# A change to a kernel

A Trainium2 kernel in raw Bass. Each change is traced through the code before it is run; then its result is given, and at the end why.

## The kernel

This version passes the check below. Parts that the changes do not touch are left out, as marked.

~~~python
from contextlib import ExitStack
import numpy as np
import concourse.bass as bass
from concourse import mybir
from concourse.alu_op_type import AluOpType as ALU
ACT = mybir.ActivationFunctionType
AX_X = mybir.AxisListType.X
F32 = mybir.dt.float32
F16 = mybir.dt.float16
I32 = mybir.dt.int32
P = 128
L = 512
T = L // P
D = 128
H = 16
HD = D // H
R = 32
HG = P // R
G = H // HG
WINDOW = 64
MASKED = -1.0e30
NO_MIN = 3.0e38
NV = HD + 1
VW = H * NV + R - NV
I0 = 352
I1 = 344
E = 4
NE = E + 1
# ... lines 29 to 31 left out
BX = T * D // FP4
NT = I0 // FP4
BH = T * I0 // FP4
BW = (6 * D + I0) // FP4
HALF_STEP = 1.5 * 2.0 ** 22
EPS = 1e-5
SC = float(HD) ** -0.25
NQKV1 = 3 * D + E
STEPS = [(g, i) for g in range(G) for i in range(T)]
NS = len(STEPS)
SLOTS = NS * HG
BLOCKS_TO = [sum(i + 1 for _, i in STEPS[:n]) for n in range(NS + 1)]
NBLK = BLOCKS_TO[NS]
RING_AT = [0, 512, 1536, 3072]
NPB = 4
NLIN = 6
ATT = SLOTS
L1 = 2 * SLOTS
# ... lines 50 to 52 left out
HID_AMAX, HID_STEP, HID_SCALED = (18, 19, 34, 35), 36, (38, 39, 40, 41)
HID_MAGIC, HID_ADD, HID_SUB, HID_MUL = (48, 50, 52, 54), (56, 58, 60, 62), (57, 59, 61, 63), (64, 66, 68, 70)
TURN_H, FUTURE_V, FUTURE_Y = (ATT + 11, ATT + 13, ATT + 13, ATT + 15), ATT + 61, ATT + 63
WO, WO_LAST, ADD_X1 = (L1 + 7, L1 + 8, L1 + 9, L1 + 11), L1 + 12, L1 + 13
TURN_X1, QKV1 = L1 + 19, L1 + 20
ROPE1 = (1, 1, 3, 3)
KV, TURN_Q32 = (L1 + 29, L1 + 29, L1 + 31), L1 + 30
STACK1 = (L1 + 31, L1 + 35, L1 + 41, L1 + 45)
LIN = [L1 + (33, 35, 37, 41, 43, 45, 49, 51)[v // 2] for v in range(H)]
INTRA = (L1 + 37, L1 + 42, L1 + 46, L1 + 53)
TOT, TURN_O1 = (L1 + 55, L1 + 57, L1 + 59, L1 + 61), L1 + 63
ROUTER = L1 + 31
GATE1 = [L1 + p for p in (25, 28, 31, 33, 35, 37, 40, 42, 44, 47, 49, 52, 54, 57, 60)]
DOWN1 = [GATE1[3 * e + 2] + 4 for e in range(NE - 1)] + [L1 + 65]
TURNS = (("x", (TURN_X,)), ("xq", (TURN_XQ,)), ("stack0", STACK0), ("hid", TURN_H), ("xn1", (TURN_X1,)),
         ("stack1", STACK1), ("q32", (TURN_Q32,)), ("intra", INTRA), ("o1", (TURN_O1,)))
EXTRAS = (("fx", (FUTURE_X,)), ("fv", (FUTURE_V,)), ("fy", (FUTURE_Y,)), ("kv", KV), ("lin", LIN), ("tot", TOT))
def at(table, p):
    return [(name, k) for name, places in table for k, place in enumerate(places) if place == p]
class Signal:
    def __init__(self, sem, per):
        self.sem, self.per = sem, per
    def at(self, b, k):
        return b * self.per + k
class Schedule:
    def __init__(self, nb):
        self.nb = nb
        self.turn, self.score, self.g_ps, self.g_taken = {}, {}, {}, {}
        self.units, taken = [], [0, 0]
        def gate_ticket(key, k):
            self.g_ps[key], self.g_taken[key] = len(self.g_ps), taken[k]
            taken[k] += 1
# ... lines 85 to 108 left out
        self.unit = {key: n for n, key in enumerate(self.units)}
    def has(self, b):
        return 0 <= b < self.nb
    def slots(self):
        for f in range(-1, self.nb + 2):
            for s in range(SLOTS if f <= self.nb else 8):
                yield f, s
    def beside(self, f, s):
        return [(b, SLOTS * (f - b + 1) + s) for b in range(f - 2, f + 2) if self.has(b)]
    def blocks(self, f, s):
        b, m = divmod(NS * f + s // HG - 2, NS)
        if s % 2 or not self.has(b):
            return []
        return [(b, m, k) for k in (s % HG, s % HG + 1) if k <= STEPS[m][1]]
    def blocks_before(self, f, s):
        if s % HG:
            return []
        return [blk for back in (4, 2) for blk in self.blocks(*divmod(SLOTS * f + s - back, SLOTS))]
def build(nc, x, wq, wk, wv, wo, wo_pad, bias, tau, tau_col_in, wg, wu, wd, wqkv1, wout1, eg, eu, ed,
          cos, sin, ident, tri, inv_row, inv_col, head_mask, head_of, suffix, sel, lower, out):
    NB = x.shape[0]
    plan = Schedule(NB)
    has = plan.has
    with ExitStack() as ctx:
        def sb(name, shape, dt=F32):
            return ctx.enter_context(nc.sbuf_tensor(name, shape, dt))
        def signal(name, per=1):
            return Signal(ctx.enter_context(nc.semaphore(name)), per)
# ... lines 137 to 147 left out
        bias_t = sb("bias_t", [P, 1 + H, 256])
        tau_t = sb("tau_t", [P, H])
        tau_col = sb("tau_col", [P, 1])
        tau_row = sb("tau_row", [P, T, H])
        tau_future = sb("tau_future", [P, L])
        minus_half = sb("minus_half", [P, T])
        eps_t = sb("eps_t", [P, T])
        wqkv0_t = sb("wqkv0_t", [P, 3 * D])
        wo_t = sb("wo_t", [P, D])
        wo_pad_t = sb("wo_pad_t", [P, G, D])
        wgq = sb("wgq", [P, 384])
        wuq = sb("wuq", [P, 384])
        wdq = sb("wdq", [P, 3, D])
        wqkv1_t = sb("wqkv1_t", [P, NQKV1])
        wout1_t = sb("wout1_t", [P, D])
        eg_t = sb("eg_t", [P, NE, I1])
        eu_t = sb("eu_t", [P, NE, I1])
        ed_t = sb("ed_t", [P, NE, 3, D])
        x_t = sb("x_t", [P, T, D])
        x1 = sb("x1", [P, T, D])
# ... lines 168 to 172 left out
        xq = sb("xq", [P, T * D])
        xn1 = xq[:, :].rearrange("p (t d) -> p t d", t=T)
# ... lines 175 to 191 left out
        v_future = sb("v_future", [P, T - 1, H])
        y_future = sb("y_future", [P, T - 1, D])
        hid = sb("hid", [P, T * I0])
        hqT = sb("hqT", [P, T, 3, P])
        ring = sb("ring", [P, 5120])
        neg_max = sb("neg_max", [P, 2, HG])
        row_sum = sb("row_sum", [P, 2, HG])
        row_rcp = sb("row_rcp", [P, 2, HG])
        pb = sb("pb", [P, NPB, HG * P])
        o_stack = sb("o_stack", [P, G, L])
        lin = sb("lin", [P, NLIN, T, P])
        nd = sb("nd", [P, G, L])
        elu_m = sb("elu_m", [P, 3, 2 * D])
        qT32 = sb("qT32", [P, L])
        oT = qT32
        den = sb("den", [P, 2, H])
        state = sb("state", [P, T - 1, H * NV])
        state_d = sb("state_d", [P, H * NV])
        gl = sb("gl", [P, T, E])
# ... lines 211 to 217 left out
        ps = ctx.enter_context(nc.psum_tensor("ps", [P, 8, 512], F32))
        def bank(k):
            return ps[:, k, :]
        def bank16(k):
            return ps[:, k, :].bitcast(F16)
        def score_bank(q):
            return q % 2
        def turn_bank(q):
            return 2 + q % 2
        PV, G0, G1, Y = 4, 5, 6, 7
        WEIGHT_BANKS = (PV, Y, 1)
# ... lines 229 to 240 left out
        y_out = signal("y_stored", 16)
        two = lambda name, per=1: [signal(f"{name}_{k}", per) for k in range(2)]
# ... lines 243 to 247 left out
        xn_ok = two("xn_ready", T)
# ... lines 249 to 268 left out
        s_taken = signal("scores_taken")
        t_ps = signal("turned_in_psum")
        t_taken = two("turned_taken")
        g_ps = signal("gates_in_psum")
        g_taken = two("gates_taken")
        y_ps = signal("output_in_psum", 1 + NE)
        y_taken = signal("output_taken", 1 + NE)
        pv_ps = signal("pv_in_psum", NBLK)
        os_ok = signal("o_stack_ready", G)
        exp_ok = signal("exp_with_sum", NS * HG)
        rcp_ok = signal("row_rcp_ready", NS)
        p_ok = signal("probs_scaled", NS * HG)
        tanh_ok = signal("tanh_ready")
        kvd_ok = signal("state_masked", T - 2)
        st_ok = signal("state_ready", T - 2)
        den_ok = signal("denominator_ready", T)
        dr_ok = signal("denominator_rcp", T)
        r_ok = signal("router_step", 16)
        rexp_ok = signal("router_exp")
# ... lines 288 to 291 left out
        for k, w in enumerate((wg, wu)):
            for c, (r0, n) in enumerate(CH0):
                fp4_weights.append((hid[0:n, (3 * k + c) * D:(3 * k + c + 1) * D], w[r0:r0 + n, :]))
        fp4_weights.append((hid[:, 6 * D:6 * D + I0], wd))
        inv_row_t = ring[:, 0:L]
        consts = [
            (inv_row_t, inv_row), (inv_col_t[:, :], inv_col), (head_of_t[:, :], head_of),
            (tau_t[:, :], bass.AP(tau.tensor, 0, [[0, P], [1, H]])), (tau_col[:, :], tau_col_in),
        ]
        consts_late = [(bias_t[:, 1:1 + H, 64:256], bias), (wo_t[:, :], wo), (wo_pad_t[:, :, :], wo_pad)]
        consts_layer1 = [
            (wqkv1_t[:, :], wqkv1), (tri_t[:, :], tri), (head_mask_t[:, :, :], head_mask), (lower_t[:, :, :], lower),
            (sel_t[:, :], sel.rearrange("p r c -> p (r c)")),
            (wout1_t[:, :], wout1), (eg_t[:, :, :], eg), (eu_t[:, :, :], eu),
        ]
        for c, (r0, n) in enumerate(CH1):
            consts_layer1.append((ed_t[0:n, :, c, :], ed[:, r0:r0 + n, :].rearrange("e i d -> i e d")))
        N_FIRST, N_WLOAD, N_CONST, N_LATE, N_L1 = (16 * len(v) for v in (first, fp4_weights, consts, consts_late, consts_layer1))
        def ring_of(i, r):
            w = (i + 1) * P
            return ring[:, RING_AT[i] + r * w:RING_AT[i] + (r + 1) * w]
        def block_index(b, m, k):
            return NBLK * b + BLOCKS_TO[m] + k
        def gate_out(layer, u):
            if layer == 0:
                return P, I0, hid[:, u * I0:(u + 1) * I0]
            e, c = divmod(u, 3)
            return CH1[c][1], L, h1[0:CH1[c][1], e % 2, c, :]
        def gate_out_free(eng, layer, b, u):
            if layer == 0:
                if has(b - 1):
                    eng.wait_ge(t_ps.sem, plan.turn["hid", b - 1, u] + 1)
            else:
                e, c = divmod(u, 3)
                if c == 0 and (b or e >= 2):
                    eng.wait_ge(y_ps.sem, y_ps.at(b, e) if e >= 2 else y_ps.at(b - 1, 5 + e))
        def gate_stored(layer, b, u):
            return plan.g_taken["gate", layer, b, u] + 1
        def blocks(ap):
            return ap.rearrange("p (n k) -> p n k", k=FP4)
        block = ctx.enter_context(nc.Block())
        @block.sync
        def _(sp):
            def load(b):
                sp.dma_start(x_t[:, :, :], x[bass.ds(b, 1)].rearrange("b (t p) d -> p (b t) d", p=P)).then_inc(x_in.sem, 16)
            def load_residual(b):
                sp.dma_start(x1[:, :, :], x[bass.ds(b, 1)].rearrange("b (t p) d -> p (b t) d", p=P)).then_inc(x1_in.sem, 16)
            def store(b):
                sp.wait_ge(y_taken.sem, y_taken.at(b, 1 + NE))
                sp.dma_start(out[bass.ds(b, 1)].rearrange("b (t p) d -> p (b t) d", p=P), x1[:, :, :]).then_inc(y_out.sem, 16)
            load(0)
            for dst, src in first:
                sp.dma_start(dst, src).then_inc(s_first.sem, 16)
            for dst, src in fp4_weights:
                sp.dma_start(dst, src).then_inc(s_wload.sem, 16)
            for dst, src in consts:
                sp.dma_start(dst, src).then_inc(s_const.sem, 16)
            for dst, src in consts_late:
                sp.dma_start(dst, src).then_inc(s_late.sem, 16)
            for dst, src in consts_layer1:
                sp.dma_start(dst, src).then_inc(s_l1.sem, 16)
            load_residual(0)
            for f in range(-1, NB + 2):
                if has(f + 2):
                    sp.wait_ge(xn_ok[0].sem, xn_ok[0].at(f + 1, T))
                    load(f + 2)
                if has(f - 2):
                    store(f - 2)
                    if has(f - 1):
                        sp.wait_ge(y_out.sem, y_out.at(f - 2, 16))
                        load_residual(f - 1)
            sp.wait_ge(y_out.sem, y_out.at(NB - 1, 16))
        @block.vector
        def _(dve):
            def fp4_steps(src, buf, n, done, b):
                amax, step, rcp = (buf[:, k, 0:n] for k in (0, 1, 0))
                dve.tensor_reduce(amax, blocks(src), AX_X, ALU.max, apply_absolute_value=True).then_inc(done.sem, 1)
                dve.wait_ge(done.sem, done.at(b, 1))
                dve.tensor_scalar(step, amax, 1.0 / 6.0, 1e-12, ALU.mult, ALU.max).then_inc(done.sem, 1)
                dve.wait_ge(done.sem, done.at(b, 2))
                dve.reciprocal(rcp, step).then_inc(done.sem, 1)
            def fp4_magic(m, a, done, b, k=0):
                dve.tensor_scalar(m.bitcast(I32), a.bitcast(I32), 0x7F800000, None, ALU.bitwise_and).then_inc(done.sem, 1)
                dve.wait_ge(done.sem, done.at(b, k + 1))
                dve.tensor_scalar(m, m, 1.0, HALF_STEP, ALU.max, ALU.mult).then_inc(done.sem, 1)
# ... lines 377 to 384 left out
            for k in range(2):
                ones = vx0[:, k, :, 0:H * NV].rearrange("p t (h c) -> p t h c", c=NV)[:, :, :, HD]
                dve.memset(ones, 1.0)
            dve.memset(bias_t[:, 0, :], 0.0).then_inc(s_set.sem, 1)
            W, WM = hid[:, 0:BW * FP4], ring[:, L:L + BW * FP4]
            def weights(s):
# ... lines 391 to 417 left out
            def norm_stats(b, layer, src):
                for t in range(T):
                    dve.bn_stats(stats[:, layer, t, :], src[:, t, :]).then_inc(stats_ok[layer].sem, 1)
                for t in range(T):
                    dve.wait_ge(stats_ok[layer].sem, stats_ok[layer].at(b, t + 1))
                    dve.nop(nofuse=True)
                    dve.bn_aggr(moments[:, layer, t, :], stats[:, layer, t, :]).then_inc(mom_ok[layer].sem, 1)
            def norm_shift(b, layer):
                dve.wait_ge(rstd_ok[layer].sem, rstd_ok[layer].at(b, 1))
                dve.scalar_tensor_tensor(out=shift[:, layer, :], in0=moments[:, layer, :, 0], scalar=-1.0, in1=rstd[:, layer, :],
                                         op0=ALU.mult, op1=ALU.mult).then_inc(shift_ok[layer].sem, 1)
# ... lines 429 to 446 left out
            def biased(b, s):
# ... lines 448 to 452 left out
                if r == 0 and NS * b + n >= T:
                    bb, m = divmod(NS * b + n - T, NS)
                    dve.wait_ge(t_ps.sem, plan.turn["probs", bb, m, i] + 1)
                src, dst = bank(score_bank(q))[:, 0:w * P], ring_of(i, r)
                if w <= 2:
# ... lines 458 to 465 left out
            def row_rcp_of(b, m):
                dve.wait_ge(exp_ok.sem, exp_ok.at(b, HG * (m + 1)))
                if NS * b + m >= 2:
                    dve.wait_ge(p_ok.sem, HG * (NS * b + m - 1))
                dve.reciprocal(row_rcp[:, m % 2, :], row_sum[:, m % 2, :]).then_inc(rcp_ok.sem, 1)
            def store_stack0(b, g):
                q = plan.turn["stack0", b, g]
                dve.wait_ge(t_ps.sem, q + 1)
                dve.tensor_copy(qkT0[:, g, :, :], bank16(turn_bank(q)).rearrange("p (a n) -> p a n", a=2)).then_inc(t_taken[q % 2].sem, 1)
            def from_scores(b, name, k):
# ... lines 476 to 506 left out
            def silu(layer, b, u):
                rows, n, v = gate_out(layer, u)
                k = plan.unit[layer, b, u]
                dve.wait_ge(tanh_ok.sem, k + 1)
                gate_out_free(dve, layer, b, u)
                dve.scalar_tensor_tensor(out=v, in0=tanh_t[0:rows, k % 2, 0:n], scalar=1.0, in1=bank(G0)[0:rows, 0:n],
                                         op0=ALU.add, op1=ALU.mult).then_inc(g_taken[0].sem, 1)
            def hidden(layer, b, u):
                rows, n, v = gate_out(layer, u)
                dve.wait_ge(g_ps.sem, plan.g_ps["up", layer, b, u] + 1)
                dve.wait_ge(g_taken[0].sem, gate_stored(layer, b, u))
                dve.scalar_tensor_tensor(out=v, in0=v, scalar=0.5, in1=bank(G1)[0:rows, 0:n],
                                         op0=ALU.mult, op1=ALU.mult).then_inc(g_taken[1].sem, 1)
            def elu_low(b, t):
                dve.wait_ge(qk_ok[1].sem, qk_ok[1].at(b, t + 1))
                if t >= 3:
                    dve.wait_ge(elu_ok.sem, elu_ok.at(b, t - 2))
                dve.tensor_scalar(elu_m[:, t % 3, :], qk[:, t, :], 0.0, None, ALU.min).then_inc(elum_ok.sem, 1)
            def elu_high(b, t):
                dve.wait_ge(elue_ok.sem, elue_ok.at(b, t + 1))
                dve.scalar_tensor_tensor(out=qk[:, t, :], in0=qk[:, t, :], scalar=0.0, in1=elu_m[:, t % 3, :],
                                         op0=ALU.max, op1=ALU.add).then_inc(elu_ok.sem, 1)
# ... lines 529 to 586 left out
            def hidden_amax(b, t):
                dve.wait_ge(g_taken[1].sem, plan.g_taken["up", 0, b, t] + 1)
                dve.tensor_reduce(q_step[:, 0, t * NT:(t + 1) * NT], blocks(hid[:, t * I0:(t + 1) * I0]), AX_X, ALU.max,
                                  apply_absolute_value=True).then_inc(h_amax_ok.sem, 1)
            def hidden_step(b):
                dve.wait_ge(h_amax_ok.sem, h_amax_ok.at(b, T))
                dve.tensor_scalar(q_step[:, 1, :], q_step[:, 0, :], 1.0 / 6.0, 1e-12, ALU.mult, ALU.max).then_inc(h_step_ok.sem, 1)
                dve.wait_ge(h_step_ok.sem, h_step_ok.at(b, 1))
                dve.reciprocal(q_step[:, 0, :], q_step[:, 1, :]).then_inc(h_step_ok.sem, 1)
            def hidden_magic(b, t):
                tile = slice(t * I0, (t + 1) * I0)
                dve.wait_ge(h_scaled.sem, h_scaled.at(b, t + 1))
                fp4_magic(q_m[:, tile], hid[:, tile], h_magic, b, 2 * t)
            def products(b, p):
                for layer, places in enumerate((GATE0, GATE1)):
                    if p - 1 in places:
                        silu(layer, b, places.index(p - 1))
                    if p - 2 in places:
                        hidden(layer, b, places.index(p - 2))
# ... lines 606 to 627 left out
            def beside(b, p):
                if p == 0:
                    dve.wait_ge(x_in.sem, x_in.at(b, 16))
                    norm_stats(b, 0, x_t)
                if p == 3:
                    dve.wait_ge(xn_ok[0].sem, xn_ok[0].at(b, T))
                    fp4_steps(xn[:, :, :].rearrange("p t d -> p (t d)"), x_step, BX, x_step_ok, b)
                if p == 6:
                    dve.wait_ge(x_scaled.sem, x_scaled.at(b, 1))
                    fp4_magic(x_m[:, :], xq[:, :], x_magic, b)
                if p in HID_AMAX:
                    hidden_amax(b, HID_AMAX.index(p))
                if p == HID_STEP:
                    hidden_step(b)
                if p in HID_MAGIC:
                    hidden_magic(b, HID_MAGIC.index(p))
                if p == ROUTER - 3:
                    router(b, 1)
                    router(b, 2)
                if 0 <= p - ROUTER < 7:
                    router(b, 2 * (p - ROUTER) + 3)
                    router(b, 2 * (p - ROUTER) + 4)
                for e in range(NE):
                    if p == DOWN1[e] + 4:
                        accumulate(b, e)
# ... lines 653 to 677 left out
        def _(pool):
# ... lines 679 to 683 left out
            def by_block(v, n):
                return v.unsqueeze(2).broadcast_to([P, n, FP4])
            def times_block(dst, src, v, n, done):
                pool.tensor_tensor(blocks(dst), blocks(src), by_block(v, n), ALU.mult).then_inc(done.sem, 1)
            def rstd_of(b, layer):
                pool.wait_ge(mom_ok[layer].sem, mom_ok[layer].at(b, T))
                pool.tensor_tensor(rstd[:, layer, :], moments[:, layer, :, 1], eps_t[:, :], ALU.add).then_inc(var_ok[layer].sem, 1)
                pool.wait_ge(var_ok[layer].sem, var_ok[layer].at(b, 1))
                pool.tensor_tensor(rstd[:, layer, :], rstd[:, layer, :], minus_half[:, :], ALU.pow).then_inc(rstd_ok[layer].sem, 1)
            def rope_add(b, layer, t):
                pool.wait_ge(prod_ok[layer].sem, prod_ok[layer].at(b, t + 1))
                pool.tensor_tensor(qk[:, t, :], prod[:, t % 2, 0, :], prod[:, t % 2, 1, :], ALU.add).then_inc(qk_ok[layer].sem, 1)
            def stack_low(b, layer, t):
                pool.wait_ge(hi_ok[layer].sem, hi_ok[layer].at(b, 2 * t + 2))
                q = qk[:, t, 0:D].rearrange("p (h x) -> p h x", x=HD)
                kk = qk[:, t, D:2 * D].rearrange("p (h x) -> p h x", x=HD)
                pool.tensor_tensor(qx[layer][:, t, :, 16:24], q, qx[layer][:, t, :, 0:8], ALU.subtract).then_inc(lo_ok[layer].sem, 1)
                pool.tensor_tensor(kx[layer][:, t, :, 8:16], kk, kx[layer][:, t, :, 0:8], ALU.subtract).then_inc(lo_ok[layer].sem, 1)
            def scale_probs(b, m, r):
                g, i = STEPS[m]
                pool.wait_ge(rcp_ok.sem, rcp_ok.at(b, m + 1))
                e = ring_of(i, r)
                pool.tensor_scalar(e, e, row_rcp[:, m % 2, r:r + 1], tau_row[:, i, HG * g + r:HG * g + r + 1],
                                   ALU.mult, ALU.add).then_inc(p_ok.sem, 1)
            def part(v, t):
                return v[:, t * I0:(t + 1) * I0]
            def beside(b, p):
                if p == 1:
                    rstd_of(b, 0)
                if p == 4:
                    pool.wait_ge(x_step_ok.sem, x_step_ok.at(b, 3))
                    if has(b - 3):
                        pool.wait_ge(t_ps.sem, plan.turn["o1", b - 3, 0] + 1)
                    times_block(xq[:, :], xn[:, :, :].rearrange("p t d -> p (t d)"), x_step[:, 0, :], BX, x_scaled)
                if p == 7:
                    pool.wait_ge(x_magic.sem, x_magic.at(b, 2))
                    pool.tensor_tensor(xq[:, :], xq[:, :], x_m[:, :], ALU.add).then_inc(x_fp4.sem, 1)
                if p == 8:
                    pool.wait_ge(x_fp4.sem, x_fp4.at(b, 1))
                    pool.tensor_tensor(xq[:, :], xq[:, :], x_m[:, :], ALU.subtract).then_inc(x_fp4.sem, 1)
                if p == 9:
                    pool.wait_ge(x_fp4.sem, x_fp4.at(b, 2))
                    times_block(xq[:, :], xq[:, :], x_step[:, 1, :], BX, x_fp4)
                if 0 <= p - QKV0 - 2 < T:
                    rope_add(b, 0, p - QKV0 - 2)
                if 0 <= p - QKV0 - 4 < T:
                    stack_low(b, 0, p - QKV0 - 4)
                if p in HID_SCALED:
                    t = HID_SCALED.index(p)
                    pool.wait_ge(h_step_ok.sem, h_step_ok.at(b, 2))
                    times_block(part(hid, t), part(hid, t), q_step[:, 0, t * NT:(t + 1) * NT], NT, h_scaled)
                if p in HID_ADD:
                    t = HID_ADD.index(p)
                    pool.wait_ge(h_magic.sem, h_magic.at(b, 2 * t + 2))
                    pool.tensor_tensor(part(hid, t), part(hid, t), part(q_m, t), ALU.add).then_inc(h_added.sem, 1)
                if p in HID_SUB:
                    t = HID_SUB.index(p)
                    pool.wait_ge(h_added.sem, h_added.at(b, t + 1))
                    pool.tensor_tensor(part(hid, t), part(hid, t), part(q_m, t), ALU.subtract).then_inc(h_rounded.sem, 1)
                if p in HID_MUL:
                    t = HID_MUL.index(p)
                    pool.wait_ge(h_rounded.sem, h_rounded.at(b, t + 1))
                    times_block(part(hid, t), part(hid, t), q_step[:, 1, t * NT:(t + 1) * NT], NT, h_fp4)
                if p == ADD_X1 + 2:
                    rstd_of(b, 1)
                for t in range(T):
                    if p == QKV1 + ROPE1[t] + 1:
                        rope_add(b, 1, t)
                if 0 <= p - QKV1 - 7 < T:
                    stack_low(b, 1, p - QKV1 - 7)
# ... lines 754 to 765 left out
        def _(act):
            def turned(key, dst, width=L):
                q = plan.turn[key]
                act.wait_ge(t_ps.sem, q + 1)
                act.copy(dst, bank(turn_bank(q))[:, 0:width]).then_inc(t_taken[q % 2].sem, 1)
            def store_v(b, layer, t):
                if layer == 0:
                    act.wait_ge(prod_ok[0].sem, prod_ok[0].at(b, t + 1))
                    if b >= 2:
                        act.wait_ge(pv_ps.sem, pv_ps.at(b - 2, NBLK))
                    dst = vx0[:, b % 2, t, :]
                else:
                    act.wait_ge(glog_ok.sem, glog_ok.at(b, t + 1))
                    dst = vx1[:, t, :]
                act.copy(dst[:, 0:H * NV].rearrange("p (h c) -> p h c", c=NV)[:, :, 0:HD],
                         bank(G0 + t % 2)[:, 2 * D:3 * D].rearrange("p (h x) -> p h x", x=HD)).then_inc(g_taken[t % 2].sem, 1)
            def stack_high(b, layer, t):
                if layer:
                    act.wait_ge(elu_ok.sem, elu_ok.at(b, t + 1))
                else:
                    act.wait_ge(qk_ok[0].sem, qk_ok[0].at(b, t + 1))
                    if t == 0 and has(b - 1):
                        act.wait_ge(t_ps.sem, plan.turn["stack0", b - 1, G - 1] + 1)
                q = qk[:, t, 0:D].rearrange("p (h x) -> p h x", x=HD).unsqueeze(2).broadcast_to([P, H, 2, HD])
                kk = qk[:, t, D:2 * D].rearrange("p (h x) -> p h x", x=HD).unsqueeze(2).broadcast_to([P, H, 2, HD])
                act.copy(qx[layer][:, t, :, 0:16].rearrange("p h (a x) -> p h a x", x=HD), q).then_inc(hi_ok[layer].sem, 1)
                act.copy(kx[layer][:, t, :, :].rearrange("p h (a x) -> p h a x", x=16)[:, :, :, 0:HD], kk).then_inc(hi_ok[layer].sem, 1)
            def store_stack1(b, g):
                q = plan.turn["stack1", b, g]
                act.wait_ge(t_ps.sem, q + 1)
                act.copy(qkT1[:, g % 2, :, :], bank16(turn_bank(q)).rearrange("p (a n) -> p a n", a=2)).then_inc(t_taken[q % 2].sem, 1)
            def exp_with_sum(b, s):
                n, r = divmod(s, HG)
                act.wait_ge(s_taken.sem, plan.score["score", b, s] + 1)
                if r == 0 and NS * b + n >= 2:
                    act.wait_ge(rcp_ok.sem, NS * b + n - 1)
                e = ring_of(STEPS[n][1], r)
                act.activation(e, e, ACT.Exp, bias=neg_max[:, n % 2, r:r + 1], scale=-1.0,
                               accum_out=row_sum[:, n % 2, r:r + 1]).then_inc(exp_ok.sem, 1)
            def store_probs(b, m, k):
                c, q = block_index(b, m, k), plan.turn["probs", b, m, k]
                act.wait_ge(t_ps.sem, q + 1)
                if c >= NPB:
                    act.wait_ge(pv_ps.sem, c - NPB + 1)
                act.activation(pb[:, c % NPB, :], bank(turn_bank(q)), ACT.Relu).then_inc(t_taken[q % 2].sem, 1)
            def store_o(b, g):
                act.wait_ge(pv_ps.sem, pv_ps.at(b, BLOCKS_TO[T * (g + 1)]))
                if g == 0 and b:
                    act.wait_ge(y_ps.sem, y_ps.at(b - 1, 1))
                act.copy(o_stack[:, g, :], bank(PV)).then_inc(os_ok.sem, 1)
            def tanh_gate(layer, b, u):
                rows, n, v = gate_out(layer, u)
                k = plan.unit[layer, b, u]
                act.wait_ge(g_ps.sem, plan.g_ps["gate", layer, b, u] + 1)
                if k >= 2:
                    act.wait_ge(g_taken[0].sem, gate_stored(*plan.units[k - 2]))
                act.activation(tanh_t[0:rows, k % 2, 0:n], bank(G0)[0:rows, 0:n], ACT.Tanh, scale=0.5).then_inc(tanh_ok.sem, 1)
            def elu_exp(b, t):
                act.wait_ge(elum_ok.sem, elum_ok.at(b, t + 1))
                act.activation(elu_m[:, t % 3, :], elu_m[:, t % 3, :], ACT.Exp).then_inc(elue_ok.sem, 1)
            def norm(b, layer, src, dst):
                act.wait_ge(shift_ok[layer].sem, shift_ok[layer].at(b, 1))
                for t in range(T):
                    act.activation(dst[:, t, :], src[:, t, :], ACT.Identity, bias=shift[:, layer, t:t + 1],
                                   scale=rstd[:, layer, t:t + 1]).then_inc(xn_ok[layer].sem, 1)
            def beside(b, p):
                if p == 2:
                    norm(b, 0, x_t, xn)
                if p == ADD_X1 + 3:
                    if has(b + 2):
                        act.wait_ge(t_ps.sem, plan.turn["xq", b + 2, 0] + 1)
                    norm(b, 1, x1, xn1)
                if p == TURN_X:
                    turned(("x", b, 0), xnT[:, :])
                if p == TURN_XQ:
                    turned(("xq", b, 0), xqT[:, :])
                if 0 <= p - QKV0 - 1 < T:
                    store_v(b, 0, p - QKV0 - 1)
                if 0 <= p - QKV0 - 3 < T:
                    stack_high(b, 0, p - QKV0 - 3)
                for layer, places in enumerate((GATE0, GATE1)):
                    if p in places:
                        tanh_gate(layer, b, places.index(p))
                for name, t in at((("hid", TURN_H),), p):
                    turned(("hid", b, t), hqT[:, t, :, :].rearrange("p c n -> p (c n)"), 3 * P)
                if p == TURN_X1:
                    turned(("xn1", b, 0), xn1T[:, :])
                for t in range(T):
                    if p == QKV1 + ROPE1[t]:
                        store_v(b, 1, t)
                if 0 <= p - QKV1 - 3 < T:
                    elu_exp(b, p - QKV1 - 3)
                if 0 <= p - QKV1 - 6 < T:
                    stack_high(b, 1, p - QKV1 - 6)
                if p == ROUTER - 2:
                    act.wait_ge(r_ok.sem, r_ok.at(b, 2))
                    act.activation(gs[:, 0, :, :], gl[:, :, :], ACT.Exp).then_inc(rexp_ok.sem, 1)
                if p in STACK1:
                    store_stack1(b, STACK1.index(p))
                if p == TURN_Q32:
                    turned(("q32", b, 0), qT32[:, :])
                if p in INTRA:
                    g = INTRA.index(p)
                    turned(("intra", b, g), nd[:, g, :])
                if p == TURN_O1:
                    turned(("o1", b, 0), oT[:, :])
            act.wait_ge(s_set.sem, 3)
            def store_weights():
                for k in range(3):
                    act.wait_ge(s_wT.sem, k + 1)
                    src = bank(WEIGHT_BANKS[k])
                    if k < 2:
                        act.copy((wgq, wuq)[k][:, :], src[:, 0:384]).then_inc(s_wTs.sem, 1)
                    else:
                        act.copy(wdq[:, 0:2, :], src[:, 0:2 * D].rearrange("p (c d) -> p c d", c=2)).then_inc(s_wTs.sem, 1)
                        act.copy(wdq[0:CH0[2][1], 2, :], src[0:CH0[2][1], 2 * D:3 * D]).then_inc(s_wTs.sem, 1)
            for f, s in plan.slots():
                if f == -1 and s == GATE0[0]:
# ... lines 884 to 888 left out
                for blk in plan.blocks(f, s):
                    store_probs(*blk)
                if has(f) and s % 2 == 0:
                    exp_with_sum(f, s + 1)
                for b, m, k in plan.blocks_before(f, s):
                    if STEPS[m][1] == T - 1 and k == T - 1:
                        store_o(b, STEPS[m][0])
                for b, p in plan.beside(f, s):
                    beside(b, p)
        @block.tensor
        def _(pe):
            idf, id16 = identf[:, :], ident16[:, :]
            pe.wait_ge(s_first.sem, N_FIRST)
            pe.wait_ge(s_set.sem, 4)
            def turn_weights():
                pe.wait_ge(s_wq.sem, 9)
                for k in range(2):
                    for c in range(3):
                        last = pe.transpose(bank(WEIGHT_BANKS[k])[:, c * P:(c + 1) * P], hid[:, (3 * k + c) * D:(3 * k + c + 1) * D], idf)
                    last.then_inc(s_wT.sem, 1)
                for c, (r0, n) in enumerate(CH0):
                    last = pe.transpose(bank(WEIGHT_BANKS[2])[0:n, c * P:(c + 1) * P], hid[:, 6 * D + r0:6 * D + r0 + n], idf)
                last.then_inc(s_wT.sem, 1)
            def score_ticket(key):
                q = plan.score[key]
                if q >= 2:
                    pe.wait_ge(s_taken.sem, q - 1)
                return bank(score_bank(q))
            def turn_ticket(key):
                q = plan.turn[key]
                if q >= 2:
                    pe.wait_ge(t_taken[q % 2].sem, q // 2)
                return q
            def wait_turned(key):
                q = plan.turn[key]
                pe.wait_ge(t_taken[q % 2].sem, q // 2 + 1)
            def turn(key, src):
                o = bank(turn_bank(turn_ticket(key)))
                for t in range(T):
                    last = pe.transpose(o[:, t * P:(t + 1) * P], src(t), idf)
                last.then_inc(t_ps.sem, 1)
            def gate_bank_free(key, k):
                if plan.g_taken[key]:
                    pe.wait_ge(g_taken[k].sem, plan.g_taken[key])
            def qkv(b, layer, t):
                w = wqkv1_t if layer else wqkv0_t
                gate_bank_free(("qkv", layer, b, t), t % 2)
                if t == 0:
                    wait_turned(("xn1" if layer else "x", b, 0))
                pe.matmul(bank(G0 + t % 2)[:, 0:w.shape[1]], (xn1T if layer else xnT)[:, t * P:(t + 1) * P], w[:, :],
                          start=True, stop=True).then_inc(g_ps.sem, 1)
            def stack(b, layer, g):
                pe.wait_ge(lo_ok[layer].sem, lo_ok[layer].at(b, 2 * T))
                o = bank16(turn_bank(turn_ticket((f"stack{layer}", b, g))))
                for a, v in enumerate((qx[layer], kx[layer])):
                    for t in range(T):
                        last = pe.transpose(o[:, (a * T + t) * P:(a * T + t + 1) * P],
                                            v[:, t, HG * g:HG * (g + 1), :].rearrange("p h r -> p (h r)"), id16)
                last.then_inc(t_ps.sem, 1)
            def scores(b, s):
                n, r = divmod(s, HG)
                g, i = STEPS[n]
                rows = slice(R * r, R * (r + 1))
                if i == 0 and r == 0:
                    wait_turned(("stack0", b, g))
                o = score_ticket(("score", b, s))
                pe.matmul(o[:, 0:(i + 1) * P], qkT0[rows, g, 0, i * P:(i + 1) * P], qkT0[rows, g, 1, 0:(i + 1) * P],
                          start=True, stop=True).then_inc(s_ps.sem, 1)
            def turn_probs(b, m, k):
                i = STEPS[m][1]
                if k == 0:
                    pe.wait_ge(p_ok.sem, p_ok.at(b, HG * (m + 1)))
                o = bank(turn_bank(turn_ticket(("probs", b, m, k))))
                for r in range(HG):
                    last = pe.transpose(o[:, r * P:(r + 1) * P], ring_of(i, r)[:, k * P:(k + 1) * P], idf)
                last.then_inc(t_ps.sem, 1)
            def pv(b, m, k):
                g, i = STEPS[m]
# ... lines 967 to 970 left out
                if i == 0 and k == 0 and G * b + g:
                    pe.wait_ge(os_ok.sem, os_ok.at(b, g))
                for r in range(HG):
                    v0 = NV * (HG * g + r)
# ... lines 975 to 977 left out
            def into_scores(b, name, k):
                if name == "fx":
                    pe.wait_ge(xn_ok[0].sem, xn_ok[0].at(b, T))
                    o = score_ticket((name, b, k))
                    for j in range(1, T):
# ... lines 983 to 1019 left out
            def gate(layer, b, u):
                if layer == 0 and u == 0:
                    wait_turned(("xq", b, 0))
                gate_bank_free(("gate", layer, b, u), 0)
                if layer == 0:
                    last = pe.matmul(bank(G0)[:, 0:I0], xqT[:, u * P:(u + 1) * P], wgq[:, 0:I0], start=True, stop=True)
                else:
                    e, c = divmod(u, 3)
                    r0, n = CH1[c]
                    last = pe.matmul(bank(G0)[0:n, :], eg_t[:, e, r0:r0 + n], xn1T[:, :], start=True, stop=True)
                last.then_inc(g_ps.sem, 1)
            def up(layer, b, u):
                gate_bank_free(("up", layer, b, u), 1)
                if layer == 0:
                    last = pe.matmul(bank(G1)[:, 0:I0], xqT[:, u * P:(u + 1) * P], wuq[:, 0:I0], start=True, stop=True)
                else:
                    e, c = divmod(u, 3)
                    r0, n = CH1[c]
                    last = pe.matmul(bank(G1)[0:n, :], eu_t[:, e, r0:r0 + n], xn1T[:, :], start=True, stop=True)
                last.then_inc(g_ps.sem, 1)
            def turn_hidden(b, t):
                if t == 0:
                    pe.wait_ge(h_fp4.sem, h_fp4.at(b, T))
                o = bank(turn_bank(turn_ticket(("hid", b, t))))
                for c, (r0, n) in enumerate(CH0):
                    last = pe.transpose(o[0:n, c * P:(c + 1) * P], hid[:, t * I0 + r0:t * I0 + r0 + n], idf)
                last.then_inc(t_ps.sem, 1)
            def down0(b, t):
                if t == 0 and b:
                    pe.wait_ge(y_taken.sem, y_taken.at(b, 0))
                wait_turned(("hid", b, t))
                for c, (r0, n) in enumerate(CH0):
                    pe.matmul(bank(Y)[:, t * D:(t + 1) * D], hqT[0:n, t, c, :], wdq[0:n, c, :], start=(t == 0 and c == 0), stop=False)
            def attention_out(b, t):
                if t == 0:
                    pe.wait_ge(os_ok.sem, os_ok.at(b, G - 1))
                    pe.wait_ge(s_taken.sem, plan.score["fy", b, 0] + 1)
                ts = slice(t * P, (t + 1) * P)
                o = bank(Y)[:, t * D:(t + 1) * D]
                if t < T - 1:
                    pe.matmul(o, tau_future[:, ts], y_future[:, t, :], start=False, stop=False)
                for g in range(G - 1):
                    pe.matmul(o, o_stack[:, g, ts], wo_pad_t[:, g, :], start=False, stop=False)
            def attention_out_last(b):
                pe.wait_ge(os_ok.sem, os_ok.at(b, G))
                for t in range(T):
                    last = pe.matmul(bank(Y)[:, t * D:(t + 1) * D], o_stack[:, G - 1, t * P:(t + 1) * P], wo_pad_t[:, G - 1, :],
                                     start=False, stop=(t == T - 1))
                last.then_inc(y_ps.sem, 1)
            def intra(b, g):
                pe.wait_ge(s_taken.sem, plan.score["lin", b, HG * g + HG - 1] + 1)
                o = bank(turn_bank(turn_ticket(("intra", b, g))))
                for t in range(T):
                    for r in range(HG):
                        v = HG * g + r
                        last = pe.matmul(o[R * r:R * (r + 1), t * P:(t + 1) * P], vx1[:, t, NV * v:NV * v + R],
                                         lin[:, v % NLIN, t, :], start=True, stop=True)
                last.then_inc(t_ps.sem, 1)
            def down1(b, e, t):
                if t == 0:
# ... lines 1080 to 1089 left out
                if t == T - 1:
                    last.then_inc(y_ps.sem, 1)
            def beside(b, p):
                if p == TURN_X:
                    pe.wait_ge(xn_ok[0].sem, xn_ok[0].at(b, T))
                    turn(("x", b, 0), lambda t: xn[:, t, :])
                if 0 <= p - QKV0 < T:
                    qkv(b, 0, p - QKV0)
                if p == TURN_XQ:
                    pe.wait_ge(x_fp4.sem, x_fp4.at(b, 3))
                    turn(("xq", b, 0), lambda t: xq[:, t * D:(t + 1) * D])
                for layer, places in enumerate((GATE0, GATE1)):
                    if p in places:
                        gate(layer, b, places.index(p))
                    if p - 1 in places:
                        up(layer, b, places.index(p - 1))
                if p in STACK0:
                    stack(b, 0, STACK0.index(p))
                for name, t in at((("hid", TURN_H),), p):
                    turn_hidden(b, t)
                if p in WO:
                    down0(b, WO.index(p))
                    attention_out(b, WO.index(p))
                if p == WO_LAST:
                    attention_out_last(b)
                if p == TURN_X1:
                    pe.wait_ge(xn_ok[1].sem, xn_ok[1].at(b, T))
                    turn(("xn1", b, 0), lambda t: xn1[:, t, :])
                if 0 <= p - QKV1 < T:
                    qkv(b, 1, p - QKV1)
                if p in STACK1:
                    stack(b, 1, STACK1.index(p))
                if p == TURN_Q32:
                    pe.wait_ge(elu_ok.sem, elu_ok.at(b, T))
                    turn(("q32", b, 0), lambda t: qk[:, t, 0:D])
                if p in INTRA and p % 2:
                    intra(b, INTRA.index(p))
                if p == TURN_O1:
                    pe.wait_ge(s_taken.sem, plan.score["tot", b, T - 1] + 1)
                    turn(("o1", b, 0), lambda t: o_t[:, t, :])
                for e in range(NE):
                    if 0 <= p - DOWN1[e] < T:
                        down1(b, e, p - DOWN1[e])
# ... lines 1133 to 1184 left out
def kernel(**inputs):
    from concourse import bacc
    from concourse.bass_utils import run_bass_kernel_spmd
    a = {k: np.asarray(v) for k, v in inputs.items()}
    b = a["L0_attn_biases"]
    behind = np.arange(P)[:, None] + WINDOW - np.arange(192)[None, :]
    bias = np.where((behind >= 0) & (behind <= WINDOW), b[:, np.clip(behind, 0, WINDOW)],
                    np.where(behind < 0, np.float32(MASKED), np.float32(0))).astype(np.float32).transpose(1, 0, 2)
    wo = a["L0_attn_Wo"].T
    wo_pad = np.zeros((G, HG, R, D), np.float32)
    wo_pad[:, :, 0:HD, :] = wo.reshape(G, HG, HD, D)
    s = lambda e, w: np.concatenate([a[f"L1_ffn_{e}"], a[f"L1_ffn_{w}"][None]], 0)
    data = {
        "x": a["L0_attn_x"], "wq": a["L0_attn_Wq"].T, "wk": a["L0_attn_Wk"].T, "wv": a["L0_attn_Wv"].T,
        "wo": wo, "wo_pad": wo_pad.transpose(1, 2, 0, 3).reshape(P, G, D), "bias": bias, "tau": a["L0_attn_tau"],
        "tau_col_in": np.concatenate([a["L0_attn_tau"], np.zeros(P - H, np.float32)])[:, None],
        "wg": a["L0_ffn_w_gate"], "wu": a["L0_ffn_w_up"], "wd": a["L0_ffn_w_down"],
        "wqkv1": np.concatenate([a["L1_attn_w_qkv"], a["L1_ffn_gate_w"].T], 1), "wout1": a["L1_attn_w_out"],
        "eg": s("eg", "sg").transpose(2, 0, 1), "eu": s("eu", "su").transpose(2, 0, 1),
        "ed": s("ed", "sd").transpose(0, 2, 1),
    } | shape_constants()
    nc = bacc.Bacc("TRN2", target_bir_lowering=False, num_devices=1, dynamic_dma_scratch_size=8192)
    arrays, args = {}, {}
    for name, v in data.items():
        v = np.ascontiguousarray(v)
        arrays[name] = v
        args[name] = nc.dram_tensor(name, v.shape, mybir.dt.from_np(v.dtype), kind="ExternalInput").ap()
    out = nc.dram_tensor("out", a["L0_attn_x"].shape, F32, kind="ExternalOutput").ap()
    build(nc, out=out, **args)
# ... lines 1214 to 1216 left out
~~~

## The check

Each version is built for the chip and then run in the instruction-level simulator with its race detector on. The run must end, and the outputs must be finite and agree with the reference within bounds. A version can fail by a data race, a semaphore race, a deadlock, NaN or inf, wrong values, a read of memory that it has not written, or a refusal by the build. The simulator fills memory that was never written with NaN and refuses most reads of bytes that still belong to an earlier tile. The race detector takes semaphore waits and drains, with what follows from them, as order. Queue order serves between TensorE's matmuls and transposes, except in the row-tile case below; on another engine it does not order a compute instruction's write after an earlier compute instruction's read, whatever the distance. It also counts as data races, when nothing orders them, two engines on one PSUM bank and 32-partition quadrant, reads included; two matmuls from different row tiles of one tiling mode into one bank and quadrant; and two Pool instructions in which different Q7 cores both read or both write the same 16 partitions, the cores being counted from each operand's start partition. A wait on an engine's compute instruction covers its earlier compute instructions. Most reads of SBUF or PSUM bytes last written under another tensor's name are refused, padding included.

## Change 1, to the kernel above

~~~diff
--- before.py
+++ after.py
@@ -64,6 +64,8 @@
 ROUTER = L1 + 31
 GATE1 = [L1 + p for p in (25, 28, 31, 33, 35, 37, 40, 42, 44, 47, 49, 52, 54, 57, 60)]
 DOWN1 = [GATE1[3 * e + 2] + 4 for e in range(NE - 1)] + [L1 + 65]
+STORE_Y = L1 + 70
+PACK_O = tuple(NS * (g + 1) + 9 for g in range(G))
 TURNS = (("x", (TURN_X,)), ("xq", (TURN_XQ,)), ("stack0", STACK0), ("hid", TURN_H), ("xn1", (TURN_X1,)),
          ("stack1", STACK1), ("q32", (TURN_Q32,)), ("intra", INTRA), ("o1", (TURN_O1,)))
 EXTRAS = (("fx", (FUTURE_X,)), ("fv", (FUTURE_V,)), ("fy", (FUTURE_Y,)), ("kv", KV), ("lin", LIN), ("tot", TOT))
@@ -124,7 +126,7 @@
         if s % HG:
             return []
         return [blk for back in (4, 2) for blk in self.blocks(*divmod(SLOTS * f + s - back, SLOTS))]
-def build(nc, x, wq, wk, wv, wo, wo_pad, bias, tau, tau_col_in, wg, wu, wd, wqkv1, wout1, eg, eu, ed,
+def build(nc, x, wq, wk, wv, wo, bias, tau, tau_col_in, wg, wu, wd, wqkv1, wout1, eg, eu, ed,
           cos, sin, ident, tri, inv_row, inv_col, head_mask, head_of, suffix, sel, lower, out):
     NB = x.shape[0]
     plan = Schedule(NB)
@@ -154,7 +156,6 @@
         eps_t = sb("eps_t", [P, T])
         wqkv0_t = sb("wqkv0_t", [P, 3 * D])
         wo_t = sb("wo_t", [P, D])
-        wo_pad_t = sb("wo_pad_t", [P, G, D])
         wgq = sb("wgq", [P, 384])
         wuq = sb("wuq", [P, 384])
         wdq = sb("wdq", [P, 3, D])
@@ -198,7 +199,8 @@
         row_sum = sb("row_sum", [P, 2, HG])
         row_rcp = sb("row_rcp", [P, 2, HG])
         pb = sb("pb", [P, NPB, HG * P])
-        o_stack = sb("o_stack", [P, G, L])
+        o_stack = sb("o_stack", [P, 2, L])
+        o_rows = sb("o_rows", [P, L])
         lin = sb("lin", [P, NLIN, T, P])
         nd = sb("nd", [P, G, L])
         elu_m = sb("elu_m", [P, 3, 2 * D])
@@ -275,6 +277,7 @@
         y_taken = signal("output_taken", 1 + NE)
         pv_ps = signal("pv_in_psum", NBLK)
         os_ok = signal("o_stack_ready", G)
+        or_ok = two("o_rows_ready", 16 * HG * G // 2)
         exp_ok = signal("exp_with_sum", NS * HG)
         rcp_ok = signal("row_rcp_ready", NS)
         p_ok = signal("probs_scaled", NS * HG)
@@ -298,7 +301,7 @@
             (inv_row_t, inv_row), (inv_col_t[:, :], inv_col), (head_of_t[:, :], head_of),
             (tau_t[:, :], bass.AP(tau.tensor, 0, [[0, P], [1, H]])), (tau_col[:, :], tau_col_in),
         ]
-        consts_late = [(bias_t[:, 1:1 + H, 64:256], bias), (wo_t[:, :], wo), (wo_pad_t[:, :, :], wo_pad)]
+        consts_late = [(bias_t[:, 1:1 + H, 64:256], bias), (wo_t[:, :], wo)]
         consts_layer1 = [
             (wqkv1_t[:, :], wqkv1), (tri_t[:, :], tri), (head_mask_t[:, :, :], head_mask), (lower_t[:, :, :], lower),
             (sel_t[:, :], sel.rearrange("p r c -> p (r c)")),
@@ -339,6 +342,13 @@
             def store(b):
                 sp.wait_ge(y_taken.sem, y_taken.at(b, 1 + NE))
                 sp.dma_start(out[bass.ds(b, 1)].rearrange("b (t p) d -> p (b t) d", p=P), x1[:, :, :]).then_inc(y_out.sem, 16)
+            def pack_o(b, g):
+                sp.wait_ge(os_ok.sem, os_ok.at(b, g + 1))
+                if g == 0 and b:
+                    sp.wait_ge(y_ps.sem, y_ps.at(b - 1, 1))
+                for r in range(HG):
+                    h = HG * g + r
+                    sp.dma_start(o_rows[HD * h:HD * (h + 1), :], o_stack[R * r:R * r + HD, g % 2, :]).then_inc(or_ok[g % 2].sem, 16)
             load(0)
             for dst, src in first:
                 sp.dma_start(dst, src).then_inc(s_first.sem, 16)
@@ -351,15 +361,18 @@
             for dst, src in consts_layer1:
                 sp.dma_start(dst, src).then_inc(s_l1.sem, 16)
             load_residual(0)
-            for f in range(-1, NB + 2):
-                if has(f + 2):
-                    sp.wait_ge(xn_ok[0].sem, xn_ok[0].at(f + 1, T))
-                    load(f + 2)
-                if has(f - 2):
-                    store(f - 2)
-                    if has(f - 1):
-                        sp.wait_ge(y_out.sem, y_out.at(f - 2, 16))
-                        load_residual(f - 1)
+            for f, s in plan.slots():
+                for b, p in plan.beside(f, s):
+                    if p == 3 and has(b + 1):
+                        sp.wait_ge(xn_ok[0].sem, xn_ok[0].at(b, T))
+                        load(b + 1)
+                    if p in PACK_O:
+                        pack_o(b, PACK_O.index(p))
+                    if p == STORE_Y:
+                        store(b)
+                    if p == STORE_Y + 1 and has(b + 1):
+                        sp.wait_ge(y_out.sem, y_out.at(b, 16))
+                        load_residual(b + 1)
             sp.wait_ge(y_out.sem, y_out.at(NB - 1, 16))
         @block.vector
         def _(dve):
@@ -810,9 +823,9 @@
                 act.activation(pb[:, c % NPB, :], bank(turn_bank(q)), ACT.Relu).then_inc(t_taken[q % 2].sem, 1)
             def store_o(b, g):
                 act.wait_ge(pv_ps.sem, pv_ps.at(b, BLOCKS_TO[T * (g + 1)]))
-                if g == 0 and b:
-                    act.wait_ge(y_ps.sem, y_ps.at(b - 1, 1))
-                act.copy(o_stack[:, g, :], bank(PV)).then_inc(os_ok.sem, 1)
+                if G * b + g >= 2:
+                    act.wait_ge(or_ok[g % 2].sem, 16 * HG * (G // 2 * b + g // 2))
+                act.copy(o_stack[:, g % 2, :], bank(PV)).then_inc(os_ok.sem, 1)
             def tanh_gate(layer, b, u):
                 rows, n, v = gate_out(layer, u)
                 k = plan.unit[layer, b, u]
@@ -831,10 +844,6 @@
             def beside(b, p):
                 if p == 2:
                     norm(b, 0, x_t, xn)
-                if p == ADD_X1 + 3:
-                    if has(b + 2):
-                        act.wait_ge(t_ps.sem, plan.turn["xq", b + 2, 0] + 1)
-                    norm(b, 1, x1, xn1)
                 if p == TURN_X:
                     turned(("x", b, 0), xnT[:, :])
                 if p == TURN_XQ:
@@ -895,6 +904,11 @@
                         store_o(b, STEPS[m][0])
                 for b, p in plan.beside(f, s):
                     beside(b, p)
+                for b, p in plan.beside(f, s):
+                    if p == ADD_X1 + 3:
+                        if has(b + 2):
+                            act.wait_ge(t_ps.sem, plan.turn["xq", b + 2, 0] + 1)
+                        norm(b, 1, x1, xn1)
         @block.tensor
         def _(pe):
             idf, id16 = identf[:, :], ident16[:, :]
@@ -1052,18 +1066,14 @@
                     pe.matmul(bank(Y)[:, t * D:(t + 1) * D], hqT[0:n, t, c, :], wdq[0:n, c, :], start=(t == 0 and c == 0), stop=False)
             def attention_out(b, t):
                 if t == 0:
-                    pe.wait_ge(os_ok.sem, os_ok.at(b, G - 1))
                     pe.wait_ge(s_taken.sem, plan.score["fy", b, 0] + 1)
-                ts = slice(t * P, (t + 1) * P)
-                o = bank(Y)[:, t * D:(t + 1) * D]
                 if t < T - 1:
-                    pe.matmul(o, tau_future[:, ts], y_future[:, t, :], start=False, stop=False)
-                for g in range(G - 1):
-                    pe.matmul(o, o_stack[:, g, ts], wo_pad_t[:, g, :], start=False, stop=False)
+                    pe.matmul(bank(Y)[:, t * D:(t + 1) * D], tau_future[:, t * P:(t + 1) * P], y_future[:, t, :], start=False, stop=False)
             def attention_out_last(b):
-                pe.wait_ge(os_ok.sem, os_ok.at(b, G))
+                for k in range(2):
+                    pe.wait_ge(or_ok[k].sem, or_ok[k].at(b + 1, 0))
                 for t in range(T):
-                    last = pe.matmul(bank(Y)[:, t * D:(t + 1) * D], o_stack[:, G - 1, t * P:(t + 1) * P], wo_pad_t[:, G - 1, :],
+                    last = pe.matmul(bank(Y)[:, t * D:(t + 1) * D], o_rows[:, t * P:(t + 1) * P], wo_t[:, :],
                                      start=False, stop=(t == T - 1))
                 last.then_inc(y_ps.sem, 1)
             def intra(b, g):
@@ -1191,12 +1201,10 @@
     bias = np.where((behind >= 0) & (behind <= WINDOW), b[:, np.clip(behind, 0, WINDOW)],
                     np.where(behind < 0, np.float32(MASKED), np.float32(0))).astype(np.float32).transpose(1, 0, 2)
     wo = a["L0_attn_Wo"].T
-    wo_pad = np.zeros((G, HG, R, D), np.float32)
-    wo_pad[:, :, 0:HD, :] = wo.reshape(G, HG, HD, D)
     s = lambda e, w: np.concatenate([a[f"L1_ffn_{e}"], a[f"L1_ffn_{w}"][None]], 0)
     data = {
         "x": a["L0_attn_x"], "wq": a["L0_attn_Wq"].T, "wk": a["L0_attn_Wk"].T, "wv": a["L0_attn_Wv"].T,
-        "wo": wo, "wo_pad": wo_pad.transpose(1, 2, 0, 3).reshape(P, G, D), "bias": bias, "tau": a["L0_attn_tau"],
+        "wo": wo, "bias": bias, "tau": a["L0_attn_tau"],
         "tau_col_in": np.concatenate([a["L0_attn_tau"], np.zeros(P - H, np.float32)])[:, None],
         "wg": a["L0_ffn_w_gate"], "wu": a["L0_ffn_w_up"], "wd": a["L0_ffn_w_down"],
         "wqkv1": np.concatenate([a["L1_attn_w_qkv"], a["L1_ffn_gate_w"].T], 1), "wout1": a["L1_attn_w_out"],
~~~

### Trace

1. The hunks in order.
- New places `STORE_Y = L1 + 70` and `PACK_O = NS*(g+1)+9`.
- `wo_pad` leaves `build`; the tile `wo_pad_t` goes.
- `o_stack` shrinks from G to 2 planes; new `o_rows` [128, 512].
- New pair of semaphores `or_ok`, 128 per batch each.
- `consts_late` loses one load.
- SP gains `pack_o`, four DMAs per group from `o_stack` into `o_rows`.
- The SP loop goes from per frame to per slot.
- `store_o` changes its wait and plane.
- `norm(b, 1, ...)` on ACT moves after the other `beside` calls of its slot.
- PE: `attention_out` loses the `o_stack` matmuls; `attention_out_last` reads `o_rows` and `wo_t`.
- The host drops the padded weight.

2. Constants: T=4, H=16, HD=8, HG=4, G=4, NS=16, SLOTS=64, so ATT=64 and L1=128. `PACK_O` = (25, 41, 57, 73); `STORE_Y` = 198.

3. Do the packed rows match the weight? Group g, lane r gives h=4g+r. Rows 32r to 32r+7 of `o_stack` go to rows 8h to 8h+7 of `o_rows`. First: g=0, r=0 fills 0..7. Middle: g=2, r=1 fills 72..79. Last: g=3, r=3 fills 120..127. All 128 rows are written. The removed host code put `wo.reshape(G, HG, HD, D)` into the first HD rows of each R, so `wo` row 8h+x meets the same value. Both matmul operands are fp32 in SBUF. The values agree.

4. Can other increments meet a wait on `or_ok`? Group 0 adds 4*16=64 to `or_ok[0]`, and group 2 adds another 64. `store_o(0,2)` waits 16*4*(0+1)=64. Group 2's DMAs wait for `os_ok` 3, which that very copy raises, so they cannot supply part of the 64. `store_o(1,0)` waits 128, and `store_o(1,3)` waits 64*3=192 on `or_ok[1]`. Each is the full total issued so far. The Trainium skill's DMA page says only the full count shows that all data landed; these are full counts. `attention_out_last(b)` waits 128(b+1) on both. The next batch's group 0 waits for `y_ps.at(b, 1)`, raised after that read. This closes.

5. Are `o_stack` and `o_rows` reused safely? A plane is rewritten after the full count of its previous DMAs. `o_rows` is rewritten after `y_ps.at(b-1, 1)`, and the later groups are behind that same SP wait. The old `y_ps` wait in `store_o` protected PE reads of `o_stack`, which no longer exist. `pv` still waits `os_ok.at(b, g)` before reusing bank PV.

6. Is `wo_t` loaded before the new PE read? It is in `consts_late`, and `N_LATE` is computed from the list length. Its waits lie in left-out lines. `bias_t`, from the same group, feeds `biased`, and PE waits `s_taken` before `attention_out_last`. Nothing printed opens a fault there.

7. Where do the attention slots of a batch lie? `beside` returns p = 64*(f-b+1)+s, so frame f=b has p=64..127. `exp_with_sum(f, s + 1)` shows that attention of b runs in frame f=b. `blocks` gives m = s//4 - 2. Group 0 ends with m=3, at s=20 and 22, and `blocks_before` at s=24 issues `store_o(b, 0)`. That is p=88. Groups 1, 2 and 3 follow at p=104, 120 and 136.

8. `PACK_O` is 25, 41, 57, 73, which is 63 slots before each store. Thus SP reaches `pack_o(b, 0..2)` in frame b-1, while ACT performs those stores in frame b. SP is in order and sits in `sp.wait_ge(os_ok.sem, os_ok.at(b, g + 1))`. An early position is harmless only if nothing behind it is needed sooner.

9. Start: SP in frame -1 does `load(1)` at s=3, then `pack_o(0,0)`, `pack_o(0,1)` and `pack_o(0,2)`. The last is released by ACT in frame 0, s=56. Then `load(2)` is issued; its consumer is `norm_stats(2, ...)` at frame 1, s=0. It is late but feasible. `load(3)` likewise waits for `store_o(1,2)` at frame 1, s=56, and is needed at frame 2, s=0. The x loads close.

10. Does the residual load survive? `load_residual(b+1)` stands at p=199 of b, frame b+2, s=7, behind `store(b)` at s=6. Take b=0: both are in frame 2. Ahead of them on SP, in frame 1, stands `pack_o(2, 2)` (p=57 of batch 2 is frame 1, s=57). It waits for `os_ok` 4*2+3=11, raised by `store_o(2, 2)` in ACT's frame 2, s=56.

11. Who needs `load_residual(1)`? The place `ADD_X1 = L1 + 13 = 141` for batch 1 is frame 2, s=13. Its DVE lines are left out. Still `x1` is the residual tile, `x1_in` its load semaphore, and `norm(1, 1, x1, xn1)` on ACT at p=144 (frame 2, s=16) consumes the sum through `rstd_ok` and `shift_ok`. A correct addition needs the new x1, so batch 1 halts at s=13 until that load.

12. Can `store_o(2, 2)` happen without it? ACT reaches s=56 only after s=16, where `norm(1, 1, ...)` waits for `shift_ok[1].at(1, 1)`. That comes from Pool's `rstd_of(1, 1)` at p=143 and from DVE statistics of the added x1. The cycle: SP waits for ACT's `store_o(2,2)`; ACT waits for norm statistics of batch 1; DVE waits for `x1_in`; SP holds that load behind its wait. Even `pack_o(2, 0)` closes it, since ACT's s=24 is also past s=16.

13. Does this need a third batch? Yes: with NB=2 no `pack_o(2, ...)` is issued, and `load_residual(1)` comes in time. NB is not printed. The code's `has(b - 3)` and `has(b + 2)` branches suggest at least four batches.

14. Remaining places: the moved `norm` keeps its `t_ps` wait. The removed `os_ok` wait in `attention_out` has no reader left behind it. SBUF use falls: 2 KiB leaves with `wo_pad_t`, 4 KiB with two `o_stack` planes, and 2 KiB comes with `o_rows`.

15. Forecast: data and counts are sound, but SP reaches the packs a frame too soon and blocks the residual load. For three or more batches this holds on every schedule. The expected first failure is a deadlock in frame 2. The remaining doubt is NB and the unseen x1 wait.

Verdict before the run: it deadlocks (chance of passing: 7 in 100).

### Result

The version deadlocked.

~~~text
DeadlockException: Deadlock detected!
simulate(): machine quiescent with 62 timeline(s) still parked — deadlock:
  core 0 I-10694: parked on SemWait { wait: SyncWait { sync_type: semaphore, id: 116, ant_name: Some("moments_ready_1"), wait_mode: sem_ge_imm, wait_value: Some(8), wait_reg: None }, receive_overhead_ns: 35 }
  core 0 I-134: parked on SemWait { wait: SyncWait { sync_type: semaphore, id: 159, ant_name: Some("o_stack_ready"), wait_mode: sem_ge_imm, wait_value: Some(9), wait_reg: None }, receive_overhead_ns: 0 }
[cut]
~~~

## Trying a fix

Step 12 found it. The wait for `o_stack_ready` 9 matches `pack_o(2, 0)`, os_ok.at(2, 1); `moments_ready_1` 8 matches Pool's `rstd_of(1, 1)`, at(1, 4). The rest is cut. `PACK_O` omits `ATT`; adding it puts each pack one slot after its store, p=89, 105, 121, 137.

~~~diff
--- before.py
+++ after.py
@@ -66,5 +66,5 @@
 DOWN1 = [GATE1[3 * e + 2] + 4 for e in range(NE - 1)] + [L1 + 65]
 STORE_Y = L1 + 70
-PACK_O = tuple(NS * (g + 1) + 9 for g in range(G))
+PACK_O = tuple(ATT + NS * (g + 1) + 9 for g in range(G))
 TURNS = (("x", (TURN_X,)), ("xq", (TURN_XQ,)), ("stack0", STACK0), ("hid", TURN_H), ("xn1", (TURN_X1,)),
          ("stack1", STACK1), ("q32", (TURN_Q32,)), ("intra", INTRA), ("o1", (TURN_O1,)))
~~~

In each frame SP now issues the x load at s=3, the store at s=6, the residual load at s=7, and the previous batch's last pack at s=9, ahead of PE's `attention_out_last` at s=12. The other packs follow at s=25, 41 and 57, behind their copies. No wait then points forward, and the counts stay as traced. The remaining risk is a hidden fault in left-out lines, such as the load wait for `wo_t`; it weighs little. Chance of passing: 89 in 100.

The patched version passed the check.

The pass confirms the new places, one slot behind each copy, and clears the cycle; the patched version was not run on a chip. It cures the fault, adds no wait and gives up no part of the change. The packing, the smaller `o_stack` and the moved `norm` passed together, so none is proven alone. That the left-out load wait covers `wo_t` was a guess at unseen lines; the pass fits it. No printed line shows another place to mend.

## Why change 1 failed

The code gives the deciding rule: each engine's block runs its waits in order, so a wait on SP also holds back every load and store behind it. Before the change SP waited only on `xn_ok[0]`, `y_taken` and `y_out`, and PE read `o_stack` under its own `os_ok` waits, so no SP wait ahead of the residual load was on the `o_stack` copies of a later batch. A chip would hang too (not run); the Trainium skill's page on debugging hangs names unsatisfiable semaphore waits as a cause.

The trace in hindsight. The forecast was right. Step 8 decided it, by finding each pack 63 slots ahead of its store, and steps 10 to 12 carried that to the residual load.

Step 12 is false in "SP waits for ACT's `store_o(2,2)`": SP never gets that far. It parks at `pack_o(2, 0)`, before the pack counted in step 10. The step's own remark that `pack_o(2, 0)` also closes the cycle holds.

The result settles the doubt in step 13: that pack needs a batch with index 2, so there are at least three. Step 11 inferred the x1 wait from left-out DVE lines; Pool's parked wait fits it without naming `x1_in`. Step 6 also rested on left-out waits for `wo_t`; the patched version passed with them unchanged.

To carry over. When waits are added to an in-order queue that also issues loads, put each wait and its increment on one frame and slot count, then check that nothing queued behind the wait is needed before that increment. Test the first batch index at which the early wait stands ahead of an older batch's load, here 2.
